# A change to a kernel

A Trainium2 kernel in Tile. Each change is traced through the code before it is run; then its result is given, and at the end why.

## The inputs

From the reference program:

~~~python
kernel_name = 'mk_prb_d1_jaxref_r2_e63069'
_drawn_inputs = setup_inputs
def setup_inputs(seed: int=0):
    np.random.seed(seed)
    _w = jnp.asarray
    def _L0_attn_setup():
        import jax, jax.numpy as jnp
        import numpy as np
        B, N, DM, H = (1, 1024, 512, 16)
        CURV = 1.0
        key = jax.random.key(seed)
        ks = jax.random.split(key, 5)
        s = 1.0 / np.sqrt(DM)
        x = jax.random.normal(ks[0], (B, N, DM), dtype=jnp.float32)
        Wq = jax.random.uniform(ks[1], (DM, DM), jnp.float32, -s, s)
        Wk = jax.random.uniform(ks[2], (DM, DM), jnp.float32, -s, s)
        Wv = jax.random.uniform(ks[3], (DM, DM), jnp.float32, -s, s)
        Wo = jax.random.uniform(ks[4], (DM, DM), jnp.float32, -s, s)
        return {'x': x, 'Wq': Wq, 'Wk': Wk, 'Wv': Wv, 'Wo': Wo}
    _L0_attn_in = _L0_attn_setup()
    def _L0_ffn_setup():
        import jax, jax.numpy as jnp
        import numpy as np
        INT4_QMAX = 7.0
        def simulate_quantize_int4(w):
            scale = jnp.max(jnp.abs(w)) / INT4_QMAX
            q = jnp.clip(jnp.round(w / scale), -8.0, 7.0)
            return q * scale
        key = jax.random.key(seed)
        k_x, k_w, k_bias, k_a, k_b = jax.random.split(key, 5)
        d_in, features, rank = (512, 512, 16)
        x = jax.random.normal(k_x, (4, 4096, d_in), dtype=jnp.float32)
        kernel = jax.random.normal(k_w, (d_in, features), dtype=jnp.float32)
        bias = jax.random.normal(k_bias, (features,), dtype=jnp.float32)
        a = jax.random.normal(k_a, (d_in, rank), dtype=jnp.float32) * (1.0 / np.sqrt(d_in))
        b = jax.random.normal(k_b, (rank, features), dtype=jnp.float32) * 0.01
        return {'x': x, 'kernel': kernel, 'bias': bias, 'a': a, 'b': b}
    _L0_ffn_in = _L0_ffn_setup()
    _d = {'L0_attn_x': _L0_attn_in['x'], 'L0_attn_Wq': _L0_attn_in['Wq'], 'L0_attn_Wk': _L0_attn_in['Wk'], 'L0_attn_Wv': _L0_attn_in['Wv'], 'L0_attn_Wo': _L0_attn_in['Wo'], 'L0_ffn_kernel': _L0_ffn_in['kernel'], 'L0_ffn_bias': _L0_ffn_in['bias'], 'L0_ffn_a': _L0_ffn_in['a'], 'L0_ffn_b': _L0_ffn_in['b']}
    _x0 = _d['L0_attn_x']
    _d['L0_attn_x'] = jax.random.normal(jax.random.fold_in(jax.random.key(seed), 1), (8, 1024, 512), dtype=_x0.dtype)
    del _x0
    return _d
def setup_inputs(seed=0):
    import zlib
    import numpy as np
    out = dict(_drawn_inputs(seed))
    spreads = {}
    factors = {'L0_attn_Wq': 8.0,
     'L0_attn_Wk': 8.0,
     'L0_attn_Wv': 8.0,
     'L0_attn_Wo': 8.0,
     'L0_ffn_a': 8.0,
     'L0_ffn_b': 8.0}
    for name, (base, spread) in spreads.items():
        noise = np.random.default_rng([zlib.crc32(name.encode()), seed]).standard_normal(out[name].shape)
        drawn = base * np.exp(spread * noise) if base else spread * noise
        out[name] = jnp.asarray(drawn.astype(out[name].dtype))
    for name, factor in factors.items():
        out[name] = (out[name] * factor).astype(out[name].dtype)
    return out
~~~

## The kernel

This version passes the check below. Parts that the changes do not touch are left out, as marked.

~~~python
import math
from collections import deque
import concourse.bass as bass
import concourse.tile as tile
from concourse import mybir
from concourse._compat import with_exitstack
from concourse.masks import make_identity
F32 = mybir.dt.float32
I32 = mybir.dt.int32
F32R = mybir.dt.float32r
AF = mybir.ActivationFunctionType
ALU = mybir.AluOpType
AX = mybir.AxisListType
P = 128
HD = 32
N = 1024
HALF = 512
KT = 8
D = 512
DC = 4
LN_EPS = 1e-5
ROUND = 12582912.0
# ... lines 23 to 28 left out
KR = 102
R = 16
LR = 98
NORM_LEAST = 16.0
CAP = 2.0
DVE_CAP = 2.0
ACT_CAP = 1.5
DVE_RATE = 1.5
ACT_RATE = 0.6
LAG = 5
CREDIT = 1.5
ON_POOL = (0, 1, 2, 3, 4, 5, 6)
W = 13
M_BUFS = 2
CHAIN = 26
V_AFTER = (0, 2)
DONE = "products issued"
T_MM = 0.216
def r_(ap):
    return ap.bitcast(F32R)
def load_act_set(nc, which):
# ... lines 50 to 58 left out
class Fast:
    def __init__(self, ctx, tc, x, WqT, WkT, WvT, WoT, Wf, bias, la, lb, out, least):
        self.tc, self.nc = tc, tc.nc
        self.x, self.out, self.least = x, out, least
        self.W = dict(q=WqT, k=WkT, v=WvT, o=WoT, f=Wf)
        self.bias, self.la_in, self.lb = bias, la, lb
        self.B = x.shape[0] // N
        self.const = ctx.enter_context(tc.tile_pool(name="const", bufs=1))
        self.pool = ctx.enter_context(tc.tile_pool(name="work", bufs=1))
        self.dram = ctx.enter_context(tc.tile_pool(name="dram", bufs=2, space=bass.MemoryType.DRAM))
        self.ps = ctx.enter_context(tc.tile_pool(name="ps", bufs=1, space=bass.MemoryType.PSUM))
        self.uid = 0
        self.events = {}
        self.now = -200
        self.prologue = True
        self.flip = 0
        self.stalls = 0
        self.due = []
        self.spent = 0.0, 0.0
    def t(self, shape, tag, bufs=1, pool=None):
        self.uid += 1
        return (pool or self.pool).tile(shape, F32, tag=tag, name=f"{tag}_{self.uid}", bufs=bufs)
    def m(self, shape):
        self.uid += 1
        tag = "m"
        if self.prologue:
            self.flip = (self.flip + 1) % 2
            if self.flip:
                return self.ps.tile([P, 2 * HALF], F32, tag="psc", name=f"mp_{self.uid}", bufs=2)[
                    : shape[0], : shape[1]
                ]
# ... lines 90 to 101 stand in the diff
                act = -1.0 if a and a > act else act
                continue
            dve -= d
            act -= a
            self.spent = self.spent[0] + d, self.spent[1] + a
            f(*args)
        self.due = left
    def dma(self, steps, dst, src):
        self.after(steps, lambda: self.nc.sync.dma_start(dst, src))
    def setup(self):
        nc = self.nc
        self.ident = self.const.tile([P, P], F32, tag="ident", name="ident")
        make_identity(nc, self.ident)
        self.head_sum = self.const.tile([P, HD], F32, tag="head_sum", name="head_sum")
        nc.gpsimd.memset(self.head_sum, 0.0)
        for h in range(4):
            nc.gpsimd.memset(self.head_sum[h * HD : (h + 1) * HD, 8 * h : 8 * h + 1], 1.0)
        self.ones = self.const.tile([P, P], F32, tag="ones", name="ones")
        nc.gpsimd.memset(self.ones, 1.0)
        def constant(value, name):
            c = self.const.tile([P, 1], F32, tag=name, name=name)
            nc.gpsimd.memset(c, value)
            return c
        self.b_zero = constant(0.0, "b_zero")
        self.b_one = constant(1.0, "b_one")
        self.b_m1 = constant(-1.0, "b_m1")
        self.b_eps = constant(LN_EPS, "b_eps")
        self.fg = self.const.tile([64, 4], F32, tag="fg", name="fg")
        for rows, values in ((slice(0, 32), (0.0, 2.0, 2.0, 0.0)), (slice(32, 64), (1.0, 0.0, 0.0, 1.0))):
            for i, v in enumerate(values):
# ... lines 132 to 235 stand in the diff
        for c in range(DC):
            for i, j in ((0, 0), (0, 1), (1, 0)):
                nc.tensor.matmul(po, r_(lhs(i, c)), r_(rhs(j, c)), start=(n == 0), stop=(last and n == 11))
                n += 1
                yield
    def ln_load(self, b, k):
        xt = self.t([P, 2, D], "row", 4)
        self.nc.sync.dma_start(xt, self.tokens(self.x, b, 2 * k))
        for j in range(2):
            self.xin[b, 2 * k + j] = xt[:, j, :]
    @staticmethod
    def tokens(ap, b, t):
        r0 = b * N + t * P
        return ap[r0 : r0 + 2 * P, :].rearrange("(t p) d -> p t d", p=P)
    def ln_stats(self, b, k, j=0, mv=None):
        nc = self.nc
        if j == 0:
            mv = self.t([P, 2, 2], "mv", 4)
        stats = self.t([P, nc.vector.BN_STATS_DIM], "stats", 4)
        nc.vector.bn_stats(stats, self.xin[b, 2 * k + j])
        nc.vector.bn_aggr(mv[:, j, :], stats)
        if j == 0:
            self.after(1, self.ln_stats, b, k, 1, mv, dve=0.75)
            return
        rs = self.t([P, 2], "rs", 4)
        ve = self.t([P, 2], "ve", 4)
        nc.vector.tensor_scalar(ve, mv[:, :, 1], LN_EPS, None, ALU.add)
        self.after(1, self.ln_root, b, k, mv, rs, ve, act=0.1)
    def ln_root(self, b, k, mv, rs, ve):
        self.nc.scalar.activation(rs, ve, AF.Sqrt)
        self.after(1, self.ln_inverse, b, k, mv, rs, ve, dve=0.8)
# ... lines 267 to 275 left out
    def ln_apply(self, b, t, mean, rs):
# ... lines 277 to 279 left out
    def ln_start(self, b):
# ... lines 281 to 283 left out
        yield 0.0
    def ln_item(self, b, t):
        nc = self.nc
        while (b, t) not in self.normed:
            yield None
        if t == 0:
            self.xnT = self.t([P, 2, DC, N], "xnT")
        xnT = self.xnT
        xt = self.xin.pop((b, t))
        ptr = self.m([P, DC * P])
        for c in range(DC):
# ... lines 295 to 302 stand in the diff
        hi = xnT[:, 0, :, t * P : (t + 1) * P]
        lo = xnT[:, 1, :, t * P : (t + 1) * P]
        nc.scalar.copy(r_(hi), src)
        nc.vector.tensor_tensor(r_(lo), src, hi, ALU.subtract)
    def project_item(self, b, g, w, hf):
        nc = self.nc
        while self.chains < b * DC + g:
            yield None
        if w == 0 and hf == 0:
# ... lines 312 to 319 stand in the diff
            yield T_MM
        if hf == 1:
            self.next_w()
        yield DONE
        nc.scalar.activation(sq[w][:, cols], pp, AF.Square)
        nc.vector.tensor_scalar(raw[w][:, cols], pp, 1.0 if w else -2.0, None, ALU.mult)
# ... lines 326 to 342 left out
        self.after(1, self.norm_rows, dict(raw=self.raw, n2=n2, bg=(b, g)))
# ... lines 344 to 351 left out
        self.after(3, self.norms, st, dve=1.1)
# ... lines 353 to 359 left out
        hi = lh[:, 1, :, :]
# ... lines 361 to 367 left out
        self.after(1, self.norms_split, st, xy, lh, dve=0.7)
    def norms_split(self, st, xy, lh):
        nc = self.nc
        hi = lh[:, 1, :, :]
# ... lines 372 to 374 left out
        self.after(1, self.spread, st)
    def spread(self, st):
        nc = self.nc
        nb = self.dram.tile([2, 2, 4, N], F32, tag="nb", name=f"nb_{self.now}", bufs=2)
        nc.sync.dma_start(nb.rearrange("e w h (s j) -> (w h s) e j", j=P), st["xy"])
        st["bc"] = [self.t([P, N], "w", W) for _ in range(2)]
        for w in range(2):
            nc.sync.dma_start(st["bc"][w], nb[1 - w, w].unsqueeze(1).to_broadcast([4, HD, N]))
        nd = st["nd"] = self.dram.tile([8, 2, 4, N], F32, tag="nd", name=f"nd_{self.now}", bufs=2)
        dst = nd.rearrange("e w h (s j) -> (w h s) e j", j=P)
        lh = st["lh"]
# ... lines 386 to 394 stand in the diff
        self.after(1, self.scale_hi, st, w, act=0.95)
# ... lines 396 to 413 stand in the diff
        for w, tag in ((0, "opq"), (1, "opk")):
            op = self.t([KR, 2, N], tag, 2)
# ... lines 416 to 428 stand in the diff
        for j in range(2):
            toks = slice((t + j) * P, (t + j + 1) * P)
            po = pv[:, j * 2 * P : (j + 1) * 2 * P]
            for _ in self.passes(po, lambda i, c: xnT[:, i, c, toks], lambda i, c: wv[i][:, c, :]):
                yield T_MM / 2
        if t == KT - 2:
            self.next_w()
            self.next_w()
        yield DONE
        src = pv.rearrange("p (j k d) -> p j k d", j=2, k=2)
# ... lines 439 to 442 left out
    def value_sum(self, b, h):
        half = self.t([P, 2, 4, P], "w", W)
# ... lines 445 to 451 left out
    def value_sum_rest(self, b, h, half):
        add = self.nc.vector.tensor_tensor
# ... lines 454 to 457 left out
    def value_sum_item(self, b, h):
        nc = self.nc
        while (b, h) not in self.summed:
# ... lines 461 to 463 left out
        for i in range(4):
            for hf in range(2):
                nc.tensor.matmul(
                    pv[hf * 64 : (hf + 1) * 64, i : i + 1],
                    vs[:, i * 64 : (i + 1) * 64],
                    self.ones[:, 0:1],
# ... lines 470 to 472 left out
                yield 0.16
        yield DONE
        sv = self.t([P, 4], "sv", 4)
        nc.vector.tensor_copy(sv, pv)
# ... lines 477 to 482 stand in the diff
        cols = slice(hf * HALF, (hf + 1) * HALF)
        inner = self.inner[:, cols]
        pl = self.m([32, HALF])
        for c in range(DC):
            la = self.la[:, c, :, :].rearrange("p e r -> p (e r)")
            for i in range(2):
                first, last = (c, i) == (0, 0), (c, i) == (DC - 1, 1)
                nc.tensor.matmul(pl, r_(la), r_(xnT[:, i, c, cols]), start=first, stop=last)
                yield T_MM
        yield DONE
# ... lines 493 to 496 left out
    def ffn_item(self, b, t):
# ... lines 498 to 500 left out
        xnT, big = self.xnT, self.big
# ... lines 502 to 505 left out
        row = xr[:, t % 2, :]
        po = self.m([P, D])
        toks = slice(t * P, (t + 1) * P)
        for c in range(DC):
            for i in range(2):
                nc.tensor.matmul(
                    po, r_(xnT[:, i, c, toks]), r_(big[:, 0, c, :]), start=(c == 0 and i == 0), stop=False
                )
# ... lines 514 to 521 stand in the diff
            self.dma(1, self.park[b][t // 2], xr)
    def out_load(self, b, t):
        nc = self.nc
        if t % 2 == 0:
            self.pk[b, t] = self.t([P, 2, D], "row", 4)
            nc.sync.dma_start(self.pk[b, t], self.park[b][t // 2])
        aT = self.t([P, 2, DC, P], "aT", 2)
        src = self.attn[b].rearrange("i (c p) n -> p i c n", p=P)
        nc.sync.dma_start(aT, src[:, :, :, t * P : (t + 1) * P])
        self.out_in[b, t] = aT
    def out_item(self, b, t):
        nc = self.nc
        while b not in self.attended:
# ... lines 535 to 539 left out
        aT, pk = self.out_in.pop((b, t)), self.pk[b, t // 2 * 2]
        row = pk[:, t % 2, :]
        big = self.big
        po = self.m([P, D])
        for _ in self.passes(po, lambda i, c: aT[:, i, c, :], lambda i, c: big[:, i, c, :]):
# ... lines 545 to 551 left out
    def scores(self, i):
        nc = self.nc
        pair, kt, hh = i // 16, (i % 16) // 2, i % 2
        opq, opk = self.ops[pair]
# ... lines 556 to 565 left out
    def act1(self, i):
        self.w[i] = self.t([P, N], "w", W)
        self.nc.scalar.activation(self.w[i], self.psc[i], AF.Relu)
    def mid(self, i):
        s = self.s[i] = self.t([P, N], "w", W)
# ... lines 571 to 577 stand in the diff
    def average(self, pair, kt):
        b, g, pr = pair // 8, (pair % 8) // 2, pair % 2
        v = self.v[b, g // 2][g % 2]
        c0 = pr * 64
        self.sums("pav", pair, kt, [v[:, kt, c0 + hh * HD : c0 + (hh + 1) * HD] for hh in range(2)])
    def totals(self, pair, kt):
        self.sums("den", pair, kt, [self.ones[:, 0:HD]] * 2)
        for hh in range(2):
            del self.w[pair * 16 + kt * 2 + hh]
# ... lines 587 to 607 left out
        self.after(3, self.inverse, pair, dc, dve=0.3)
# ... lines 609 to 620 left out
        self.after(3, self.normalise, pair, rb, dve=0.6)
    def evacuate(self, pair):
        b, g, pr = pair // 8, (pair % 8) // 2, pair % 2
# ... lines 624 to 631 left out
        self.after(1, self.normalise_hi, pair, o, act=0.52)
    def normalise_hi(self, pair, o):
        hi = self.t([P, HALF], "oh", 1)
        self.nc.scalar.copy(r_(hi), o)
        self.after(1, self.normalise_lo, pair, o, hi, dve=0.6)
    def normalise_lo(self, pair, o, hi):
        b, g, pr = pair // 8, (pair % 8) // 2, pair % 2
        if pair % 8 == 0:
            self.attn[b] = self.dram.tile([2, D, N], F32, tag="attn", name=f"attn_{b}", bufs=2)
        self.nc.vector.tensor_tensor(r_(o), o, hi, ALU.subtract)
        r0 = g * P + pr * 64
        for j, part in enumerate((hi, o)):
# ... lines 644 to 650 stand in the diff
        square_sums_item=(0.0, 0.52),
        value_item=(0.0, 0.96),
        value_sum_item=(0.07, 0.0),
# ... lines 654 to 662 left out
    def run(self):
        nc = self.nc
        self.ops, self.v, self.vs, self.sv, self.park, self.attn, self.out_in = {}, {}, {}, {}, {}, {}, {}
        self.s, self.attended = {}, set()
        self.psc, self.w, self.acc, self.o = {}, {}, {}, {}
        B = self.B
        S = 128
# ... lines 670 to 680 stand in the diff
            items.append((b0, due, cost, f, args))
        for b in range(B):
            s = b * S
            def project(b, g):
                due = b * S + g * 32 - CHAIN
                for w in range(2):
                    for hf in range(2):
                        add(-10000, due, 12 * T_MM, self.project_item, b, g, w, hf)
                add(-10000, due, 0.94, self.square_sums_item, b, g)
            def norm(b, t0, t1):
# ... lines 691 to 695 left out
            def value_sum(h):
# ... lines 697 to 720 left out
            value_sum(1)
            if not last:
                add(-10000, s + S - 50, 0.0, self.ln_start, b + 1)
            project(b, 3)
            if last:
                project_out(b - 1, 0, KT)
            else:
                for n in range(4):
                    project_out(b - 1, n, n + 1)
# ... lines 730 to 781 stand in the diff
                if go and i < T:
                    self.act1(i)
                    if i + 1 < T:
# ... lines 785 to 787 left out
                for it in pending:
                    d, a = self.EVACUATE[it.__name__]
                    dve += d
                    act += a
                pending = [it for it in pending if next(it, "end") is None]
                if i < T + 1 and not self.on_pool(i - 1):
                    dve += 1.14
                if i % 16 in (LAG - 1, LAG):
                    act += 0.52
                if i >= T:
# ... lines 798 to 804 stand in the diff
                    pair, kt = j // KT, j % KT
                    odd = (i - LAG) % 2
                    (self.totals if odd else self.average)(pair, kt)
                    if kt == KT - 1:
                        self.after(1, self.evacuate_totals if odd else self.evacuate, pair)
                if self.waiting and self.waiting[0][2] * 16 - 15 <= i:
                    self.operands(*self.waiting.pop(0))
                self.spent = dve, act
                bd = min(bd + DVE_RATE, DVE_CAP)
                ba = min(ba + ACT_RATE, ACT_CAP)
# ... lines 815 to 828 left out
                while credit > 0 and (spent < CAP or i >= T):
                    if cur is None:
# ... lines 831 to 834 left out
                        it = items.popleft()
# ... lines 836 to 841 left out
                    elif c == DONE:
                        pending.append(cur)
                        cur = None
                    else:
                        credit -= c
                        spent += c
                i += go
                if go and i == T:
                    for t in range(KT):
                        items.append((i + 16, i + 20, 12 * T_MM, self.out_item, (B - 1, t)))
        import sys; print('stalls', self.stalls, file=sys.stderr)
        mn = self.t([64, 1], "mn")
        nc.vector.tensor_reduce(mn, self.norm_min, AX.X, ALU.min)
        row = self.t([1, 64], "mnr")
        nc.sync.dma_start(row, mn)
        nc.vector.tensor_reduce(self.least, row, AX.X, ALU.min)
# ... lines 858 to 861 left out
def general_block(ctx, tc, x, WqT, WkT, WvT, WoT, Wf, bias, la, lb, out):
    nc = tc.nc
    B = x.shape[0] // N
    HG = P // HD
    R = la.shape[1]
    TH = HALF // P
    load_act_set(nc, LN_EXP_SET)
    const = ctx.enter_context(tc.tile_pool(name="g_const", bufs=1))
    pool = ctx.enter_context(tc.tile_pool(name="g_work", bufs=2))
    dram = ctx.enter_context(tc.tile_pool(name="g_dram", bufs=2, space=bass.MemoryType.DRAM))
    ps_s = ctx.enter_context(tc.tile_pool(name="g_ps_s", bufs=2, space=bass.MemoryType.PSUM))
    ps_av = ctx.enter_context(tc.tile_pool(name="g_ps_av", bufs=2, space=bass.MemoryType.PSUM))
    ps_m = ctx.enter_context(tc.tile_pool(name="g_ps_m", bufs=2, space=bass.MemoryType.PSUM))
    def rows(ap, b, t):
# ... lines 876 to 878 left out
    ident = const.tile([P, P], F32, tag="ident", name="ident")
# ... lines 880 to 895 left out
    def weight(src, name):
        w = const.tile([P, DC, src.shape[1]], F32, tag=name, name=name)
        nc.scalar.dma_start(w, src.rearrange("(c p) o -> p c o", p=P))
        return w
    wq = weight(WqT, "wq")
    wk = weight(WkT, "wk")
    wv = weight(WvT, "wv")
    wf = weight(Wf, "w")
# ... lines 904 to 908 left out
    def quantise():
        flat = wf.rearrange("p c o -> p (c o)")
        most = pool.tile([P, 1], F32, tag="q_most", name="q_most", bufs=1)
        least = pool.tile([P, 1], F32, tag="q_least", name="q_least", bufs=1)
        nc.vector.tensor_reduce(most, flat, AX.X, ALU.max)
        nc.vector.tensor_reduce(least, flat, AX.X, ALU.min)
        nc.vector.scalar_tensor_tensor(most, least, -1.0, most, ALU.mult, ALU.max)
        row = ps_m.tile([1, P], F32, tag="m", name="q_row")
        nc.tensor.transpose(row, most, ident)
        one = pool.tile([1, 1], F32, tag="q_one", name="q_one", bufs=1)
        nc.vector.tensor_reduce(one, row, AX.X, ALU.max)
        every = ps_m.tile([P, 1], F32, tag="m", name="q_every")
        nc.tensor.matmul(every, ones_row, one, start=True, stop=True)
        scale = const.tile([P, 1], F32, tag="q_scale", name="q_scale")
        inv = const.tile([P, 1], F32, tag="q_inv", name="q_inv")
        nc.vector.tensor_scalar(scale, every, 1.0 / 7.0, None, ALU.mult)
        nc.vector.reciprocal(inv, scale)
        nc.vector.tensor_scalar(flat, flat, inv, ROUND, ALU.mult, ALU.add)
        nc.vector.tensor_scalar(flat, flat, ROUND, -8.0, ALU.subtract, ALU.max)
        nc.vector.tensor_scalar(flat, flat, 7.0, scale, ALU.min, ALU.mult)
    quantise()
    xnT = {}
# ... lines 931 to 933 left out
            xnT[hf] = pool.tile([P, DC, HALF], F32, tag="xnT", name=f"xnT_{hf}", bufs=4)
        dst = xnT[hf]
# ... lines 936 to 945 left out
        nc.scalar.activation(rs, rs, AF.Exp, bias=b_zero, scale=-0.5)
# ... lines 947 to 976 left out
        sq = pool.tile([P, HALF], F32, tag="sq", name=f"sq_{g}_{which}_{hf}", bufs=3)
        nc.scalar.activation(sq, pp, AF.Square, bias=b_zero)
        s.sq[which, hf] = sq
# ... lines 980 to 993 left out
        for i, which in enumerate("qk"):
# ... lines 995 to 1018 left out
        pr = ps_m.tile([64, P], F32, tag="m", name=f"pr_{g}")
        nc.tensor.transpose(pr, qa.rearrange("p h s t -> p (h s t)"), ident)
        rows = pool.tile([64, P], F32, tag="rows", name=f"rows_{g}")
        nc.vector.tensor_copy(rows, pr)
        s.nd = dram.tile([HG, 2, N], F32, tag="nd", name=f"nd_{g}")
# ... lines 1024 to 1047 left out
        src = s.nd[h].rearrange("s n -> (s n)").partition_broadcast(P)
# ... lines 1049 to 1052 left out
        r0 = (h % 2) * 64
        rows = slice(r0, r0 + HD + 2)
# ... lines 1055 to 1069 left out
        nc.scalar.activation(w, w, AF.Ln, bias=b_lift, scale=2.0**-V_SHIFT)
        nc.scalar.activation(w, w, AF.Exp, bias=b_shift, scale=0.5)
        nc.gpsimd.tensor_tensor(w, w, u, ALU.add)
        return w
    def weights(w):
        nc.scalar.activation(w, w, AF.Ln, bias=b_one, scale=2.0)
        nc.scalar.activation(w, w, AF.Exp, bias=b_zero, scale=-1.0)
# ... lines 1077 to 1123 left out
        aT = pool.tile([P, DC, P], F32, tag="aT", name=f"aT_{t}")
# ... lines 1125 to 1133 left out
    def batch(b):
# ... lines 1135 to 1150 left out
        for t in range(KT):
            emit_out(b, t)
    with tc.For_i(0, B, 1) as b:
        batch(b)
@with_exitstack
def block(ctx, tc, x, WqT, WkT, WvT, WoT, Wf, bias, la, lb, out):
    nc = tc.nc
    keep = ctx.enter_context(tc.tile_pool(name="keep", bufs=1))
    least = keep.tile([1, 1], F32, tag="least", name="least")
    fast_block(tc, x, WqT, WkT, WvT, WoT, Wf, bias, la, lb, out, least)
    apart = keep.tile([1, 1], I32, tag="apart", name="apart")
    nc.vector.tensor_scalar(apart, least, NORM_LEAST, None, ALU.is_ge)
def kernel(**inputs):
    import numpy as np
    import concourse.bacc as bacc
    from concourse.bass_utils import run_bass_kernel_spmd
    x = np.asarray(inputs["L0_attn_x"])
    B, N_, D_ = x.shape
    def transposed(name):
        return np.ascontiguousarray(np.asarray(inputs[name]).T)
    arrays = {
        "x": np.ascontiguousarray(x.reshape(B * N_, D_)),
        "WqT": transposed("L0_attn_Wq"),
        "WkT": transposed("L0_attn_Wk"),
        "WvT": transposed("L0_attn_Wv"),
# ... lines 1176 to 1182 left out
    args = [
        nc.dram_tensor(f"in_{n}", a.shape, mybir.dt.from_np(a.dtype), kind="ExternalInput").ap()
        for n, a in arrays.items()
    ]
    args.append(nc.dram_tensor("out_0", (B * N_, D_), F32, kind="ExternalOutput").ap())
# ... lines 1188 to 1192 left out
~~~

## The check

Each version is built for the chip and then run in the instruction-level simulator with its race detector on. The run must end, and the outputs must be finite and agree with the reference within bounds. A version can fail by a data race, a semaphore race, a deadlock, NaN or inf, wrong values, a read of memory that it has not written, or a refusal by the build. The simulator fills memory that was never written with NaN and refuses most reads of bytes that still belong to an earlier tile. Tile gives a tile its slot at its first write; tiles of one tag take their slots in the order in which the code first writes them, while other ready work may be reordered; a deadlock over slots is found when the kernel is built.

## Change 1, to the kernel above

~~~diff
--- before.py
+++ after.py
@@ -90,12 +90,15 @@
         return self.ps.tile(shape, F32, tag=tag, name=f"m_{self.uid}", bufs=M_BUFS)
     def after(self, steps, f, *args, dve=0.0, act=0.0):
         self.events.setdefault(max(self.now + steps, self.now + 1), []).append((f, args, dve, act))
-    def run_events(self, dve=1e9, act=1e9):
+    def run_events(self, dve=1e9, act=1e9, held=()):
         self.due += self.events.pop(self.now, [])
         self.due.sort(key=lambda e: e[0].__name__ in self.LATER)
         left = []
         for event in self.due:
             f, args, d, a = event
+            if f.__name__ in held:
+                left.append(event)
+                continue
             if d and d > dve or a and a > act:
                 left.append(event)
                 dve = -1.0 if d and d > dve else dve
@@ -132,104 +135,151 @@
                 nc.gpsimd.memset(self.fg[rows, i : i + 1], v)
         self.norm_min = self.const.tile([64, P], F32, tag="norm_min", name="norm_min")
         nc.gpsimd.memset(self.norm_min, 3e38)
-    def split_weight(self, which, scratch, layout):
-        nc = self.nc
-        w = self.t([P, DC, D], "opq", 2)
-        hi = self.t([P, DC, D], "opk", 2)
-        src = self.W[which].rearrange("(c p) o -> p c o", p=P)
+    def weight(self, which):
+        return self.W[which].rearrange("(c p) o -> p c o", p=P)
+    def fill(self, kind, n, part, w):
+        dma = self.nc.scalar.dma_start if self.prologue else self.nc.sync.dma_start
+        if kind == "qk":
+            hi, lo = (w[:, i, :, :] for i in range(2))
+            raw = self.t([P, DC, P], "w", W)
+            dma(raw, self.weight("qk"[part])[:, :, n * P : (n + 1) * P])
+            self.after(2, self.fill_hi, hi, raw, act=0.48)
+            self.after(3, self.fill_lo, kind, n, part, raw, hi, lo, dve=0.6)
+        elif part == 0:
+            self.raw_v = self.t([P, DC, 2 * P], "w", W)
+            dma(self.raw_v, self.weight("v")[:, :, n * 2 * P : (n + 1) * 2 * P])
+            self.v_hi = w
+            self.after(2, self.fill_hi, w, self.raw_v, act=0.95)
+        else:
+            self.after(3, self.fill_lo, kind, n, part, self.raw_v, self.v_hi, w, dve=1.14)
+    def fill_hi(self, hi, w):
+        self.nc.scalar.copy(r_(hi), w)
+    def fill_lo(self, kind, n, part, w, hi, lo):
+        self.nc.vector.tensor_tensor(r_(lo), w, hi, ALU.subtract)
+        self.after(1, self.fill_end, kind, n, part, hi, lo)
+    def fill_end(self, kind, n, part, hi, lo):
+        for i, half in enumerate((hi, lo)):
+            if kind == "qk":
+                d = self.w_d.setdefault((kind, n, part), self.dram_part(kind, n, part, [P, 2, DC, P])) if not i else d
+                self.nc.sync.dma_start(d[:, i, :, :], half)
+            else:
+                d = self.w_d[kind, n, i] = self.dram_part(kind, n, i, [P, DC, 2 * P])
+                self.nc.sync.dma_start(d, half)
+        self.filled.add((kind, n, part))
+    def dram_part(self, kind, n, part, shape):
+        name = f"{kind}_{n}_{part}"
+        return self.dram.tile(shape, F32, tag=name, name=name, bufs=1)
+    def next_w(self):
+        if not self.w_parts:
+            return
+        b, kind, n, part = self.w_parts.popleft()
+        w = self.t([P, 2 * DC * P], "wst", 3)
+        if kind == "qk":
+            w = w.rearrange("p (i c o) -> p i c o", i=2, c=DC)
+        else:
+            w = w.rearrange("p (c o) -> p c o", c=DC)
+        if b == 0:
+            self.fill(kind, n, part, w)
+        else:
+            self.nc.sync.dma_start(w, self.w_d[kind, n, part])
+        self.w_loaded.append(((kind, n, 1 if kind == "v" else part), w))
+    def take_w(self, parts=1):
+        return len(self.w_loaded) >= parts and all(self.w_loaded[i][0] in self.filled for i in range(parts))
+    def f_load(self):
+        self.big = self.t([P, 2, DC, D], "big")
+        self.raw_big = [self.t([P, 2, D], "aT", 2) for _ in range(2)]
+        for i, raw in enumerate(self.raw_big):
+            self.nc.scalar.dma_start(raw, self.weight("f")[:, 2 * i : 2 * i + 2, :])
+        self.f_most = self.t([P, 2, DC], "f_most")
+    def f_reduce(self, c):
+        nc = self.nc
+        wf = self.raw_big[c // 2][:, c % 2, :]
+        nc.vector.tensor_reduce(self.f_most[:, 0, c : c + 1], wf, AX.X, ALU.max)
+        nc.vector.tensor_reduce(self.f_most[:, 1, c : c + 1], wf, AX.X, ALU.min)
+        if c == DC - 1:
+            self.after(1, self.f_row, dve=0.4)
+    def f_row(self):
+        nc = self.nc
+        most = self.t([P, 2], "f_row")
+        nc.vector.tensor_reduce(most[:, 0:1], self.f_most[:, 0, :], AX.X, ALU.max)
+        nc.vector.tensor_reduce(most[:, 1:2], self.f_most[:, 1, :], AX.X, ALU.min)
+        nc.vector.scalar_tensor_tensor(most[:, 0:1], most[:, 1:2], -1.0, most[:, 0:1], ALU.mult, ALU.max)
+        row = self.t([1, P], "f_all")
+        nc.sync.dma_start(row, most[:, 0:1])
+        self.after(3, self.f_scale, row, dve=0.4)
+    def f_scale(self, row):
+        nc = self.nc
+        one = self.t([1, 2], "f_one")
+        nc.vector.tensor_reduce(one[:, 0:1], row, AX.X, ALU.max)
+        nc.vector.tensor_scalar(one[:, 0:1], one[:, 0:1], 1.0 / 7.0, None, ALU.mult)
+        nc.vector.reciprocal(one[:, 1:2], one[:, 0:1])
+        d = self.dram.tile([1, 2], F32, tag="f_one", name="f_one", bufs=1)
+        nc.sync.dma_start(d, one)
+        every = self.const.tile([P, 2], F32, tag="f_every", name="f_every")
+        nc.sync.dma_start(every, d.to_broadcast([P, 2]))
+        self.scale_f, self.inv_f = every[:, 0:1], every[:, 1:2]
         for c in range(DC):
-            nc.scalar.dma_start(w[:, c, :], src[:, c, :])
-        nc.scalar.activation(r_(hi), w, AF.Copy)
-        nc.vector.tensor_tensor(r_(w), w, hi, ALU.subtract)
-        for i, part in enumerate((hi, w)):
-            layout(scratch, i, part)
-    def quantise(self, wf):
-        nc = self.nc
-        flat = wf.rearrange("p c o -> p (c o)")
-        most = self.t([P, 1], "q_most")
-        least = self.t([P, 1], "q_least")
-        nc.vector.tensor_reduce(most, flat, AX.X, ALU.max)
-        nc.vector.tensor_reduce(least, flat, AX.X, ALU.min)
-        nc.vector.scalar_tensor_tensor(most, least, -1.0, most, ALU.mult, ALU.max)
-        row = self.m([1, P])
-        nc.tensor.transpose(row, most, self.ident)
-        one = self.t([1, 1], "q_one")
-        nc.vector.tensor_reduce(one, row, AX.X, ALU.max)
-        every = self.m([P, 1])
-        nc.tensor.matmul(every, self.ones[0:1, :], one, start=True, stop=True)
-        scale = self.scale_f = self.const.tile([P, 1], F32, tag="q_scale", name="q_scale")
-        inv = self.inv_f = self.t([P, 1], "q_inv")
-        nc.vector.tensor_scalar(scale, every, 1.0 / 7.0, None, ALU.mult)
-        nc.vector.reciprocal(inv, scale)
-        nc.vector.tensor_scalar(flat, flat, inv, ROUND, ALU.mult, ALU.add)
-        nc.vector.tensor_scalar(flat, flat, ROUND, -8.0, ALU.subtract, ALU.max)
-        nc.vector.tensor_scalar(r_(flat), flat, 7.0, None, ALU.min)
-    def weights_qk(self):
-        nc, dram = self.nc, self.dram
-        self.wqk_d = dram.tile([DC, P, 2, 2, DC, P], F32, tag="wqk_d", name="wqk_d", bufs=1)
-        for i, which in enumerate("qk"):
-            def layout(d, j, part, i=i):
-                for g in range(DC):
-                    nc.sync.dma_start(d[g, :, i, j, :, :], part[:, :, g * P : (g + 1) * P])
-            self.split_weight(which, self.wqk_d, layout)
-    def weights_v(self):
-        nc, dram = self.nc, self.dram
-        self.wv_d = dram.tile([2, P, 2, DC, 2 * P], F32, tag="wv_d", name="wv_d", bufs=1)
-        def layout(d, j, part):
-            for h in range(2):
-                nc.sync.dma_start(d[h, :, j, :, :], part[:, :, h * 2 * P : (h + 1) * 2 * P])
-        self.split_weight("v", self.wv_d, layout)
-    def weights_f(self):
-        nc = self.nc
-        wf = self.t([P, DC, D], "opq", 2)
-        src = self.W["f"].rearrange("(c p) o -> p c o", p=P)
-        for c in range(DC):
-            nc.scalar.dma_start(wf[:, c, :], src[:, c, :])
-        self.quantise(wf)
-        self.wf_d = self.dram.tile([P, DC, D], F32, tag="wf_d", name="wf_d", bufs=1)
-        nc.sync.dma_start(self.wf_d, wf)
-        rows = self.t([64, D], "aT", 2)
-        hi = self.t([64, D], "aT", 2)
+            self.after(4, self.f_steps, c, dve=0.9)
+        both = self.t([64, 2, D], "row", 4)
+        rows = both[:, 0, :]
         nc.vector.memset(rows, 0.0)
         for i in range(2):
-            nc.scalar.dma_start(rows[i * R : (i + 1) * R, :], self.lb)
-        nc.scalar.dma_start(rows[32:33, :], self.bias)
+            nc.sync.dma_start(rows[i * R : (i + 1) * R, :], self.lb)
+        nc.sync.dma_start(rows[32:33, :], self.bias)
+        self.after(4, self.f_low, both, dve=1.3)
+    def f_steps(self, c):
+        nc = self.nc
+        wf = self.raw_big[c // 2][:, c % 2, :]
+        nc.vector.tensor_scalar(wf, wf, self.inv_f, ROUND, ALU.mult, ALU.add)
+        nc.vector.tensor_scalar(wf, wf, ROUND, -8.0, ALU.subtract, ALU.max)
+        nc.vector.tensor_scalar(r_(self.big[:, 0, c, :]), wf, 7.0, None, ALU.min)
+    def f_low(self, both):
+        nc = self.nc
+        rows, hi = both[:, 0, :], both[:, 1, :]
+        self.wf_d = self.dram.tile([P, DC, D], F32, tag="wf_d", name="wf_d", bufs=1)
+        nc.sync.dma_start(self.wf_d, self.big[:, 0, :, :])
         nc.vector.tensor_scalar(rows, rows, self.inv_f[0:64], None, ALU.mult)
         nc.vector.tensor_copy(r_(hi), rows)
         nc.vector.tensor_tensor(r_(rows), rows, hi, ALU.subtract)
         self.low = self.const.tile([LR, D], F32, tag="low", name="low")
-        for i, (r0, n, part) in enumerate(((0, 32, hi), (0, 32, hi), (0, 32, rows), (32, 1, hi), (32, 1, rows))):
-            d0 = min(32 * i, 96 + i - 3) if i < 4 else 97
-            nc.sync.dma_start(self.low[d0 : d0 + n, :], part[r0 : r0 + n, :])
+        for d0, part in ((0, hi), (32, hi), (64, rows)):
+            nc.sync.dma_start(self.low[d0 : d0 + 32, :], part[0:32, :])
+        for d0, part in ((96, hi), (97, rows)):
+            nc.sync.dma_start(self.low[d0 : d0 + 1, :], part[32:33, :])
         la = self.t([P, DC, R], "la")
         self.la = self.const.tile([P, DC, 2, R], F32, tag="la2", name="la2")
-        nc.scalar.dma_start(la, self.la_in.rearrange("(c p) r -> p c r", p=P))
+        nc.sync.dma_start(la, self.la_in.rearrange("(c p) r -> p c r", p=P))
+        self.after(3, self.f_first, la, dve=0.3)
+    def f_first(self, la):
+        nc = self.nc
         nc.vector.tensor_copy(r_(self.la[:, :, 0, :]), la)
         nc.vector.tensor_tensor(r_(self.la[:, :, 1, :]), la, self.la[:, :, 0, :], ALU.subtract)
-    def weights_o(self):
+        self.big_is = "f"
+    def o_load(self):
+        self.big_is = None
+        self.big = self.t([P, 2, DC, D], "big")
+        self.raw_big = [self.t([P, 2, D], "aT", 2) for _ in range(2)]
+        for i, raw in enumerate(self.raw_big):
+            self.nc.sync.dma_start(raw, self.weight("o")[:, 2 * i : 2 * i + 2, :])
         self.wo_d = self.dram.tile([P, 2, DC, D], F32, tag="wo_d", name="wo_d", bufs=1)
-        def layout(d, j, part):
-            self.nc.sync.dma_start(d[:, j, :, :], part)
-        self.split_weight("o", self.wo_d, layout)
-    def next_w(self):
-        if not self.w_parts:
-            return
-        kind, n, part = self.w_parts.popleft()
-        w = self.t([P, 2 * DC * P], "wst", 3)
-        if kind == "qk":
-            src = self.wqk_d[n, :, part]
-            w = w.rearrange("p (i c o) -> p i c o", i=2, c=DC)
-        else:
-            src = self.wv_d[n, :, part]
-            w = w.rearrange("p (c o) -> p c o", c=DC)
-        self.nc.sync.dma_start(w, src)
-        self.w_loaded.append(w)
+        for c in range(DC):
+            self.after(4 + c, self.o_hi, c, act=0.52)
+    def o_hi(self, c):
+        self.nc.scalar.copy(r_(self.big[:, 0, c, :]), self.raw_big[c // 2][:, c % 2, :])
+        self.after(1, self.o_lo, c, dve=0.6)
+    def o_lo(self, c):
+        hi, lo = (self.big[:, i, c, :] for i in range(2))
+        self.nc.vector.tensor_tensor(r_(lo), self.raw_big[c // 2][:, c % 2, :], hi, ALU.subtract)
+        if c == DC - 1:
+            self.nc.sync.dma_start(self.wo_d, self.big)
+            self.after(1, self.load_big, "f")
     def load_big(self, which):
         self.big = self.t([P, 2, DC, D], "big")
         if which == "f":
             self.nc.sync.dma_start(self.big[:, 0, :, :], self.wf_d)
         else:
             self.nc.sync.dma_start(self.big, self.wo_d)
+        self.big_is = which
     def passes(self, po, lhs, rhs, last=True):
         nc = self.nc
         n = 0
@@ -295,8 +345,8 @@
             nc.tensor.transpose(ptr[:, c * P : (c + 1) * P], xt[:, c * P : (c + 1) * P], self.ident)
             yield 0.11
         yield DONE
-        later = {1: 2, 3: 3}.get(t) if b else {1: 3}.get(t)
-        if later:
+        later = {1: 2, 3: 3}.get(t)
+        if later and b:
             self.ln_load(b, later)
             self.after(3, self.ln_stats, b, later, dve=0.7)
         src = ptr.rearrange("p (c j) -> p c j", c=DC)
@@ -312,8 +362,10 @@
             self.raw = [self.t([P, N], f"raw{i}") for i in range(2)]
             self.sq = [self.t([P, N], "w", W) for _ in range(2)]
         if hf == 0:
-            self.wqk = self.w_loaded.popleft()
-        raw, sq, wqk, xnT = self.raw, self.sq, self.wqk, self.xnT
+            while not self.take_w():
+                yield None
+            self.wqk[w] = self.w_loaded.popleft()[1]
+        raw, sq, wqk, xnT = self.raw, self.sq, self.wqk[w], self.xnT
         pp = self.m([P, HALF])
         cols = slice(hf * HALF, (hf + 1) * HALF)
         for _ in self.passes(pp, lambda i, c: wqk[:, i, c, :], lambda i, c: xnT[:, i, c, cols]):
@@ -386,9 +438,17 @@
         nc.sync.dma_start(dst[:, 0:4, :], lh.rearrange("p l e j -> p (l e) j"))
         for i in (1, 0):
             nc.sync.dma_start(dst[:, 6 - 2 * i : 8 - 2 * i, :], lh[:, i, :, :])
-        st["od"] = self.dram.tile([2, 3, P, N], F32, tag="od", name=f"od_{self.now}", bufs=2)
+        if st["bg"] == (0, 0):
+            st["ops"] = [[self.t([KR, 2, N], tag, 2) for tag in ("opq", "opk")] for _ in range(2)]
+            for i in range(2):
+                self.last_rows(st, i, st["ops"][i])
+        else:
+            st["od"] = self.dram.tile([2, 3, P, N], F32, tag="od", name=f"od_{self.now}", bufs=2)
         self.after(3, self.scale, st, 0, dve=1.14)
         self.after(4, self.scale, st, 1, dve=1.14)
+    def last_rows(self, st, i, ops):
+        for w in range(2):
+            self.nc.sync.dma_start(ops[w][96:KR, :, :], st["nd"][2 * w : 2 * w + 6, w, 2 * i : 2 * i + 2, :])
     def scale(self, st, w):
         raw = st["raw"][w]
         self.nc.vector.tensor_tensor(raw, raw, st["bc"][w], ALU.mult)
@@ -396,18 +456,37 @@
     def scale_hi(self, st, w):
         hi = st["bc"][w]
         self.nc.scalar.copy(r_(hi), st["raw"][w])
-        dst = st["od"][w, 1 - w : 3 - w].rearrange("i p n -> p i n")
-        self.dma(1, dst, hi.unsqueeze(1).to_broadcast([P, 2, N]))
+        if "ops" in st:
+            self.after(1, self.place, st, w, hi, (1 - w, 2 - w))
+        else:
+            dst = st["od"][w, 1 - w : 3 - w].rearrange("i p n -> p i n")
+            self.dma(1, dst, hi.unsqueeze(1).to_broadcast([P, 2, N]))
         self.after(1, self.scale_lo, st, w, dve=1.14)
     def scale_lo(self, st, w):
         raw, hi = st["raw"][w], st["bc"][w]
         self.nc.vector.tensor_tensor(r_(raw), raw, hi, ALU.subtract)
-        self.dma(1, st["od"][w, 2 * w], raw)
+        b, g = st["bg"]
+        pr = (b * DC + g) * 2
+        if "ops" in st:
+            self.after(1, self.place, st, w, raw, (2 * w,))
+        else:
+            self.dma(1, st["od"][w, 2 * w], raw)
         if w == 1:
             self.chains += 1
-            b, g = st["bg"]
-            pr = (b * DC + g) * 2
-            self.after(2, self.waiting.extend, [(st, 0, pr), (st, 1, pr + 1)])
+            if "ops" in st:
+                for i, ops in enumerate(st["ops"]):
+                    self.after(2 + 3 * i, self.ops.update, {pr + i: ops})
+            else:
+                self.after(2, self.waiting.extend, [(st, 0, pr), (st, 1, pr + 1)])
+    def place(self, st, w, part, where):
+        def to(i):
+            for hh in range(2):
+                src = part[(2 * i + hh) * HD : (2 * i + hh + 1) * HD, :]
+                for r in where:
+                    dst = st["ops"][i][w][r * HD : (r + 1) * HD, hh, :]
+                    (self.nc.scalar if w else self.nc.sync).dma_start(dst, src)
+        to(0)
+        self.after(3, to, 1)
     def operands(self, st, i, pair):
         nc = self.nc
         ops = []
@@ -416,13 +495,15 @@
             for hh in range(2):
                 h = 2 * i + hh
                 nc.sync.dma_start(op[0:96, hh, :], st["od"][w, :, h * HD : (h + 1) * HD, :])
-            nc.sync.dma_start(op[96:KR, :, :], st["nd"][2 * w : 2 * w + 6, w, 2 * i : 2 * i + 2, :])
             ops.append(op)
+        self.last_rows(st, i, ops)
         self.ops[pair] = ops
     def value_item(self, b, h, t):
         nc = self.nc
         if t == 0:
-            self.wv = [self.w_loaded.popleft() for _ in range(2)]
+            while not self.take_w(2):
+                yield None
+            self.wv = [self.w_loaded.popleft()[1] for _ in range(2)]
             self.v[b, h] = [self.t([P, KT, P], "v", 4) for _ in range(2)]
         v, xnT, wv = self.v[b, h], self.xnT, self.wv
         pv = self.m([P, 2 * 2 * P])
@@ -477,6 +558,8 @@
         self.sv[b, h] = sv
     def low_rank_item(self, b, hf):
         nc = self.nc
+        while self.big_is != "f":
+            yield None
         xnT = self.xnT
         if hf == 0:
             self.inner = self.big[0:LR, 1, :, :].rearrange("p c o -> p (c o)")[:, 0:N]
@@ -514,8 +597,11 @@
                 yield T_MM
         nc.tensor.matmul(po, r_(self.inner[:, toks]), r_(self.low), start=False, stop=True)
         yield T_MM
-        if t == KT - 1 and b:
-            self.load_big("o")
+        if t == KT - 1:
+            if b:
+                self.load_big("o")
+            elif self.B > 1:
+                self.o_load()
         yield DONE
         nc.vector.scalar_tensor_tensor(row, po, self.scale_f, row, ALU.mult, ALU.add)
         if t % 2:
@@ -571,7 +657,7 @@
         self.nc.vector.scalar_tensor_tensor(s, self.psc.pop(i), 2.0, self.w[i], ALU.add, ALU.mult)
     def act2(self, i):
         self.nc.scalar.activation(self.s[i], self.s[i], AF.Sqrt)
-    def weight(self, i):
+    def weights(self, i):
         w, s = self.w[i], self.s.pop(i)
         engine = self.nc.gpsimd if self.on_pool(i) else self.nc.vector
         engine.tensor_tensor(w, w, s, ALU.subtract)
@@ -644,7 +730,8 @@
             self.dma(1, self.attn[b][j, r0 : r0 + 64, :].rearrange("p (f j) -> f p j", f=2), part)
         if pair % 8 == 7:
             self.after(2, self.attended.add, b)
-    LATER = ("ln_stats", "ln_root", "ln_inverse", "ln_apply")
+    HELD = ("f_row", "value_sum")
+    LATER = ("f_row", "f_scale", "f_steps", "f_low", "f_first", "ln_stats", "ln_root", "ln_inverse", "ln_apply")
     EVACUATE = dict(
         ln_item=(0.6, 0.48),
         project_item=(0.6, 0.52),
@@ -670,11 +757,7 @@
         self.xin, self.normed, self.chains = {}, set(), 0
         self.w_parts, self.w_loaded = deque(), deque()
         self.waiting, self.pk, self.summed = [], {}, set()
-        for k in range(3):
-            self.ln_load(0, k)
-        self.setup()
-        self.weights_qk()
-        self.weights_v()
+        self.wqk, self.filled, self.w_d, self.big_is = {}, set(), {}, None
         T = B * S
         items = deque()
         def add(b0, due, cost, f, *args):
@@ -730,52 +813,70 @@
                     norm(b + 1, 2 * n, 2 * n + 2)
                 project_out(b - 1, 4, 5)
                 project(b + 1, 0)
-        for k in range(3):
-            self.ln_stats(0, k)
         for b in range(B):
             for g in range(DC):
-                self.w_parts.extend(("qk", g, w) for w in range(2))
+                self.w_parts.extend((b, "qk", g, w) for w in range(2))
                 if g in V_AFTER:
-                    self.w_parts.extend(("v", V_AFTER.index(g), i) for i in range(2))
-        for _ in range(3):
-            self.next_w()
+                    self.w_parts.extend((b, "v", V_AFTER.index(g), i) for i in range(2))
         def drain(gen):
             for c in gen:
                 if c in (None, DONE):
                     self.now += 1
                     self.run_events()
-        for k in range(8):
-            drain(items.popleft()[3](0, k))
-        for k in range(5):
-            it = items.popleft()
-            drain(it[3](*it[4]))
-        for k in range(4):
-            it = items.popleft()
-            drain(it[3](*it[4]))
-        while len(self.waiting) < 2:
-            self.now += 1
-            self.run_events()
-        self.now += 1
-        self.run_events()
-        self.operands(*self.waiting.pop(0))
-        assert 0 in self.ops, (self.now, self.events.keys())
-        self.weights_f()
-        self.weights_o()
-        self.load_big("f")
-        self.now = -1
-        before, self.events = self.events, {}
-        for k in sorted(before):
-            self.events.setdefault(max(k, 0), []).extend(before[k])
-        self.prologue = False
         engines = {getattr(mybir.EngineType, e) for e in ("PE", "Activation", "DVE", "Pool")}
         with self.tc.manual_schedule(engines=engines):
+            self.ln_load(0, 0)
+            self.setup()
+            self.next_w()
+            self.next_w()
+            for k in range(1, 4):
+                self.ln_load(0, k)
+            self.next_w()
+            for k in range(2):
+                self.after(2 * k + 1, self.ln_stats, 0, k, dve=0.7)
+            first = [items.popleft() for _ in range(KT + 5 + 4)]
+            norm, prj, val = first[:KT], first[KT : KT + 5], first[KT + 5 :]
+            for it in norm[:4]:
+                drain(it[3](*it[4]))
+            for k in range(2, 4):
+                self.after(2 * k - 3, self.ln_stats, 0, k, dve=0.7)
+            while (0, 7) not in self.normed:
+                self.now += 1
+                self.run_events()
+            for it in prj[0:4:2] + norm[4:] + prj[1:4:2]:
+                drain(it[3](*it[4]))
+            self.f_load()
+            drain(prj[4][3](*prj[4][4]))
+            def tick(n=1):
+                for _ in range(n):
+                    self.now += 1
+                    self.run_events(held=self.HELD)
+            def drain_v(n):
+                for _ in range(n):
+                    it = val.pop(0)
+                    assert all(c is not None for c in it[3](*it[4]))
+            tick(2)
+            self.f_reduce(0)
+            self.f_reduce(1)
+            drain_v(2)
+            tick(4)
+            self.f_reduce(2)
+            self.f_reduce(3)
+            drain_v(1)
+            while 0 not in self.ops:
+                tick()
+            drain_v(1)
+            before, self.events = self.events, {}
+            for k in sorted(before):
+                self.events.setdefault(max(k - self.now, 0), []).extend(before[k])
+            self.now = -1
+            self.prologue = False
             self.scores(0)
             cur = None
             credit = 0.0
             bd = ba = 0.0
             pending = []
             i = 0
-            self.now = -1
             while i < T + LAG or items or self.events or self.due or cur is not None or pending:
                 self.now += 1
                 go = i + 1 >= T or (i + 1) // 16 in self.ops
@@ -798,7 +899,7 @@
                     dve = act = -1e9
                 if go and 0 <= i - 1 < T:
                     self.act2(i - 1)
-                    self.weight(i - 1)
+                    self.weights(i - 1)
                 av = go and 0 <= i - LAG < T
                 if av:
                     j = (i - LAG) // 2
~~~

### Trace

1. Inventory, in diff order.
 - `run_events` gains `held`.
 - `split_weight`, `quantise` and the `weights_*` functions go. `fill`, `next_w`, the `f_*` chain and the `o_*` chain replace them, on tags `w`, `wst`, `big`, `aT`, `row` and new small tiles.
 - `ln_item` loads no third pair for b=0.
 - `project_item` keys `self.wqk[w]` and waits on `take_w`.
 - For group (0,0), `place` and `last_rows` write `opq`/`opk` directly.
 - `low_rank_item` waits on `big_is`; `ffn_item` calls `o_load`.
 - The method `weight` becomes `weights`.
 - The prologue moves inside `manual_schedule`.

2. Weight layout. For qk, `hi, lo = (w[:, i, :, :] ...)` gives [128,4,128] halves, and the raw tile holds the same columns of q or k. DRAM part [P,2,DC,P] takes each half at `d[:, i, :, :]`. For v, `fill_end` runs only with part 1 and writes keys (v,n,0)=hi and (v,n,1)=lo. Later batches read exactly those keys. `w_loaded` stores (v,n,1) for both parts, so `take_w(2)` waits for the one marker that is added. The layout agrees.

3. First trips. Three `next_w` calls give qk00, qk01 and v00, filling three `wst` slots. `prj[0:4:2]` is (w0,hf0),(w1,hf0), which pops both qk parts. Does the interleaving lose w0's weights? `self.wqk[w]` keeps both until hf1. Norm tiles 0..3 cover columns 0:512 before hf0, and tiles 4..7 come before hf1. (0,hf1) calls `next_w` for v01, and (1,hf1) for qk10, each after its products were issued.

4. The assertion in `drain_v`. Let v01 be requested at time n: `fill_lo` is due n+3 and `fill_end` n+4. DONE of the two projections and of square sums advances to n+3, and `tick(2)` reaches n+5. The held names do not include these fills. (v,0,1) is therefore in `filled`, and `take_w(2)` yields no None. Value items t=2,4,6 have no printed None in their path.

5. LayerNorm. Four `row` tiles are loaded, one per pair. Statistics for k=0,1 are posted first, then k=2,3, and the loop waits for (0,7). The b=0 load at t=1 is gone, but k=3 was loaded explicitly. No pair is missing or doubled.

6. Direct operands. Old destination: hi at blocks `1 - w : 3 - w`, lo at `2 * w`. New: `(1 - w, 2 - w)` and `(2 * w,)`. w=0: hi at 1,2 and lo at 0; w=1: hi at 0,1 and lo at 2. With two heads each, rows 0:96 are covered and `last_rows` covers 96:102, so nothing stays NaN. Timing from the spread: w=1 `scale_lo` at 6, its `place` at 7, second pair at 10. `ops[0]` is published at 8 and `ops[1]` at 11, each after its DMAs are written in code. Scores therefore follow in the dependency record.

7. Is `raw0` overwritten before the late `to(1)` reads it? Its DMA is written at 9, which is main step 0 or 1 after rekeying by `k - self.now`. The next project item needs 12 products at 0.216 against 1.5 credit per step, and evacuates a step later. The old tile's last readers precede the new write; `raw1` is later still.

8. Quantisation. `f_reduce` covers c=0..3; `f_row` is held but stays in `due`, not in the rekeyed `events`, so it survives. [P,1] to [1,P] by DMA has the shape form of `mnr`. Max, 1/7 and reciprocal match the old arithmetic, and the broadcast through DRAM gives all 128 partitions both values. Can `f_low` copy `big` before `f_steps(3)`? All are due together, sorting is stable, and a refused costed event sets dve to -1, refusing later costed ones. Order holds. The `low` rows 0, 32, 64, 96, 97 match the old destinations with the same parts.

9. `big_is` is set by `f_first` after `low` and `la` are written, so the first `low_rank_item` cannot start early. At ffn (0,7) the last product reading the old `big` precedes `o_load`. Each `o_hi(c)` precedes `o_lo(c)`; at c=3 `wo_d` is stored, then f reloads one step later. All four pieces run in order, and batch 1's low rank waits for "f". Out-projection of batch 0 follows ffn of batch 1, which calls `load_big("o")`.

10. Slots of `wst`: a tile is taken only when filled, and its `fill_end` DMAs were then already written, so at most three tiles are live. No later first write waits on a reader placed behind itself.

11. Slots of `w`: 13. In steady state live w tiles reach 7 and s tiles 2, giving 9. During project group 2, two `sq`, the long-lived `raw_v` and one qk raw make 13. Around value h=1: two `bc`, one raw, one `half`, again 13. One extra would wait on PE `totals`, whose input weights are older, so a cycle does not follow at once. Other users of `w` may sit in left-out lines.

12. Engines and memory. DVE work at f scale is SBUF to SBUF; `nc.scalar.dma_start` from ACT is HWDGE per the Trainium skill's DMA page, and no dtype is cast. The DMAs' completion semaphores are generated by Tile. The `both` tile uses a fifth `row` allocation, whose earlier holder was consumed by `ln_item`. New SBUF is a few hundred bytes (`f_all` 512, `f_most` 32), replacing the small `q_*` tiles. Hidden tags prevent a total.

13. Names: `weight` now returns an AP, and its only printed step caller became `weights`. `self.w` and `self.W` stay distinct. `f.__name__` exists for lambdas, bound methods and `dict.update`.

14. Weighing. No stale read, wrong block or missing writer was found. The riskiest new access is the `w` slot pressure of raw weight tiles under fixed engine order, closed by the count of 13 against `W = 13`, with some uncertainty from left-out lines. The direct `opq`/`opk` writes close through `self.after(2 + 3 * i, self.ops.update, ...)`. The forecast is a pass, with a slot deadlock the main alternative.

Verdict before the run: it passes the check (chance of passing: 73 in 100).

### Result

The version read memory that it had not written, or went out of bounds.

~~~text
RuntimeError: Attempt to read data for sbuf tensor wst_259_1778 (id: 238) accessed memory that's potentially conflicting with
  - wst_112_744 (line 80, id: 107)
~~~

## Trying a fix

The message names a read of `wst_259_1778` from bytes still held by the earlier `wst_112_744`: the weight tile was likely read before its own first write. `fill` posts `fill_hi` two steps ahead with `act=0.48` and, independently, `fill_lo` three ahead with `dve=0.6`. After the prologue, `run_events` refuses an event whose ACT charge exceeds the budget, lowering only `act`; `fill_lo` charges DVE alone and still runs. It then reads `hi` before `fill_hi` has written it, so no dependency makes that read wait for the copy. The two `self.after` lines in `fill` set it off. The v pair has the same slip across its two parts. A repair must make `fill_hi` post `fill_lo`, as `o_hi` does for `o_lo`; for v, part 1 starts the chain, since both tiles exist then.

~~~diff
--- before.py
+++ after.py
@@ -144,15 +144,14 @@
             raw = self.t([P, DC, P], "w", W)
             dma(raw, self.weight("qk"[part])[:, :, n * P : (n + 1) * P])
-            self.after(2, self.fill_hi, hi, raw, act=0.48)
-            self.after(3, self.fill_lo, kind, n, part, raw, hi, lo, dve=0.6)
+            self.after(2, self.fill_hi, kind, n, part, raw, hi, lo, act=0.48)
         elif part == 0:
             self.raw_v = self.t([P, DC, 2 * P], "w", W)
             dma(self.raw_v, self.weight("v")[:, :, n * 2 * P : (n + 1) * 2 * P])
             self.v_hi = w
-            self.after(2, self.fill_hi, w, self.raw_v, act=0.95)
         else:
-            self.after(3, self.fill_lo, kind, n, part, self.raw_v, self.v_hi, w, dve=1.14)
-    def fill_hi(self, hi, w):
+            self.after(2, self.fill_hi, kind, n, part, self.raw_v, self.v_hi, w, act=0.95)
+    def fill_hi(self, kind, n, part, w, hi, lo):
         self.nc.scalar.copy(r_(hi), w)
+        self.after(1, self.fill_lo, kind, n, part, w, hi, lo, dve=1.14 if kind == "v" else 0.6)
     def fill_lo(self, kind, n, part, w, hi, lo):
         self.nc.vector.tensor_tensor(r_(lo), w, hi, ALU.subtract)
~~~

Each low half is now posted by the copy that writes its high half, so a refused ACT charge delays both. Unrefused fills keep their steps: high at 2, low at 3, `fill_end` at 4, so `drain_v` still finds v filled. The risk is a raw `w` tile living longer after a refusal, against `W = 13` slots under fixed engine order, or another fault that this read hid. The release was already bound to the late copy, so a pass is likelier. Chance of passing: 73 in 100.

The patched version passed the check.

The run confirms that chaining the copy to the subtraction cures the fault; the patched version was not run on a chip. The main loop's call of `run_events` stands in left-out lines; that it passes finite budgets rests on the printed `bd`, `ba`, their rates and their caps. The message does not tell whether `wst_259_1778` is a qk or a v tile, and the v hunk was not tested alone. The words "A repair must make `fill_hi` post `fill_lo`" are too strong: one event that writes both lines would order them as well. The forecast's "Unrefused fills keep their steps: high at 2" is false for v: its high copy moves from two steps after part 0's call to two after part 1's. That gives up an early copy and is slightly more order than v needs.

## Why change 1 failed

The check's rule decides: most reads of bytes that still belong to an earlier tile are refused, this one among them. Before the change `split_weight` wrote the copy and the subtraction in consecutive lines, so no budget came between them. A chip would be harmed too: by the code, `lo` would be raw minus stale bytes, and the later copy into `hi` never corrects it.

The trace in hindsight. Step 2 checked only the layout of `fill`, where "The layout agrees" is true, and did not ask whether the delays 2 and 3 keep `fill_hi` before `fill_lo`. Step 4 confirmed timing only in the prologue, where `run_events` has budgets of 1e9. Step 10 then said "a tile is taken only when filled". That is true of `take_w`, but `fill_end` follows `fill_lo`, so `filled` does not prove that `hi` was written first.

Step 8 even used the refusal rule, but between events on the same engine. Applied to `act=0.48` against `dve=0.6`, it shows that an ACT refusal leaves DVE events free. Step 9's `o_hi` posts `o_lo` from inside itself, the contrast that exposes `fill`.

Step 14's "No stale read" was found only because the search missed this one. It is false that the `w` slot pressure was the riskiest new access, and its main alternative, a slot deadlock, was not the fault. Step 11's counts of 13 rest on assumed overlaps, so they closed nothing; the patched version passes with the printed `w` allocations unchanged.

To carry over. When producer and consumer are queued as separate events, check whether a budget can refuse the producer while the consumer still runs, charged to another engine or at no cost. Where the producer can be refused while the consumer still runs, different delays are no order, and a completion flag set by the consumer does not prove that the producer ran.
